# A change to a kernel

A Trainium2 kernel in raw Bass. Each change is traced through the code before it is run; then its result is given, and at the end why.

## The inputs

From the reference program:

~~~python
kernel_name = 'mk_dlrm_tower_d1_rec_r8_f53d0b'
~~~

The reference program's inputs, by name, type and shape:

~~~text
dense_ctx: float32 [2048, 16]
ids: int32 [2048, 40]
tbl_0: float32 [12500, 32]
tbl_1: float32 [1000, 32]
tbl_2: float32 [12500, 32]
tbl_3: float32 [12500, 32]
tbl_4: float32 [1250, 32]
tbl_5: float32 [1250, 32]
tbl_6: float32 [12500, 32]
tbl_7: float32 [1250, 32]
tbl_8: float32 [12500, 32]
tbl_9: float32 [1000, 32]
tbl_10: float32 [12500, 32]
tbl_11: float32 [125000, 32]
tbl_12: float32 [125000, 32]
tbl_13: float32 [125000, 32]
tbl_14: float32 [1000, 32]
tbl_15: float32 [1250, 32]
tbl_16: float32 [1250, 32]
tbl_17: float32 [1250, 32]
tbl_18: float32 [1250, 32]
tbl_19: float32 [1000, 32]
tbl_20: float32 [125000, 32]
tbl_21: float32 [125000, 32]
tbl_22: float32 [12500, 32]
tbl_23: float32 [125000, 32]
tbl_24: float32 [1000, 32]
tbl_25: float32 [12500, 32]
tbl_26: float32 [1000, 32]
tbl_27: float32 [1250, 32]
tbl_28: float32 [12500, 32]
tbl_29: float32 [1000, 32]
tbl_30: float32 [12500, 32]
tbl_31: float32 [1000, 32]
tbl_32: float32 [1000, 32]
tbl_33: float32 [12500, 32]
tbl_34: float32 [12500, 32]
tbl_35: float32 [1000, 32]
tbl_36: float32 [1250, 32]
tbl_37: float32 [12500, 32]
tbl_38: float32 [1250, 32]
tbl_39: float32 [1000, 32]
W_top1: float32 [796, 512]
b_top1: float32 [512]
W_top2: float32 [512, 256]
b_top2: float32 [256]
W_top3: float32 [256, 1]
L0_rec_W: float32 [780, 32, 32]
~~~

## The kernel

This version passes the check below. Lines that stand in the diff are not repeated here, as marked.

~~~python
import numpy as np
import concourse.bass as bass
from concourse import mybir
from contextlib import ExitStack
FP32 = mybir.dt.float32
BF16 = mybir.dt.bfloat16
INT32 = mybir.dt.int32
INT16 = mybir.dt.int16
ALU = mybir.AluOpType
ACT = mybir.ActivationFunctionType
P = 128
BATCH, FIELDS, DIM = 2048, 40, 32
DENSE, HID1, HID2 = 16, 512, 256
PAIRS = FIELDS * (FIELDS - 1) // 2
TB = 512
TILES = BATCH // TB
BT = TB // P
PER = P // DIM
CHUNKS = FIELDS // PER
HOT = 3
HOT_FIELDS = (1, 9, 14, 19, 24, 26, 29, 31, 32, 35, 39, 4)
FIELD = HOT_FIELDS + tuple(f for f in range(FIELDS) if f not in HOT_FIELDS)
VOCAB = {f: 1250 if f == 4 else 1000 for f in HOT_FIELDS}
COLD = CHUNKS - HOT
def row_blocks(c, s):
    return -(-VOCAB[FIELD[PER * c + s]] // P)
# ... lines 27 to 65 stand in the diff
T_SLOTS = 3
ONEHOT_SLOTS = 4
ROW_SLOTS = 6
def pair(i, j):
# ... lines 70 to 122 stand in the diff
def ends_job(kind, n, c, k):
    return (kind == "turn" or (kind == "hot" and k == ROW_BLOCKS[c] - 1)
            or (kind == "hid1" and k == Z_BLOCKS - 1)
            or (kind == "hid2" and k == HID1 // P - 1) or (kind == "out" and k == HID2 // P - 1))
JOBS = [(kind, n, c) for kind, n, c, k in PLAN if ends_job(kind, n, c, k)]
JOB = {job: x for x, job in enumerate(JOBS)}
# ... lines 129 to 139 stand in the diff
        for r in range(Z_SLOTS):
            pick[p, r, PER * r + p // DIM] = 1.0
    pick_dense = np.zeros((DIM, PER, P // PER), np.float32)
    for d in range(DENSE):
        pick_dense[d, d // PER, PER * DENSE_SLOT + d % PER] = 1.0
    rows = (np.arange(P)[:, None] + P * np.arange(max(ROW_BLOCKS))[None, :]).astype(np.float32)
    return {"ident": np.eye(P, dtype=np.float32), "pick": pick, "pick_dense": pick_dense, "rows": rows}
def lay_out(inputs):
    ids = np.asarray(inputs["ids"])
    hot = np.zeros((P, BLOCKS_BEFORE[HOT], PER, DIM), np.float32)
    for c in range(HOT):
        for s in range(PER):
            table = np.asarray(inputs[f"tbl_{FIELD[PER * c + s]}"])
            padded = np.zeros((P * ROW_BLOCKS[c], DIM), np.float32)
            padded[:len(table)] = table
            hot[:, BLOCKS_BEFORE[c]:BLOCKS_BEFORE[c + 1], s] = padded.reshape(ROW_BLOCKS[c], P, DIM).transpose(1, 0, 2)
    pairs = np.asarray(inputs["L0_rec_W"])
# ... lines 157 to 172 stand in the diff
    dense[:DENSE] = np.asarray(inputs["dense_ctx"]).T
    out = {"ids": ids, "hot_ids": np.ascontiguousarray(ids[:, list(HOT_FIELDS)].T.astype(np.int16)),
           "hot": hot.reshape(P, -1), "pairs": w, "dense": dense, "w1": w1,
           "w2": np.ascontiguousarray(np.asarray(inputs["W_top2"]).reshape(-1, P, HID2).transpose(1, 0, 2)),
           "w3": np.ascontiguousarray(np.asarray(inputs["W_top3"]).reshape(-1, P).T),
           "b1": np.ascontiguousarray(np.asarray(inputs["b_top1"]).reshape(-1, P).T),
           "b2": np.ascontiguousarray(np.asarray(inputs["b_top2"]).reshape(-1, P).T)}
    out |= {f"tbl_{f}": np.ascontiguousarray(inputs[f"tbl_{f}"]) for f in FIELD[HOT * PER:]}
    return out
def dlrm_tower_kernel(nc, x, out):
    ids_v = x["ids"].rearrange("(t p) f -> p t f", p=P)
    out_v = out.rearrange("(t b) o -> t o b", b=TB)
    ctx = ExitStack()
    with ctx:
        def sb(name, shape, dt=FP32):
            return ctx.enter_context(nc.sbuf_tensor(name, shape, dt))
        def pb(name, shape):
            return ctx.enter_context(nc.psum_tensor(name, shape, FP32))
        def sem(name):
            return ctx.enter_context(nc.semaphore(name))
        et_hot = [sb(f"et_hot{c}", [P, BATCH]) for c in range(HOT)]
        et_even = [sb(f"et_even{c}", [P, TB]) for c in range(COLD)]
        w = sb("w", [P, len(W_AT), P])
        prod = sb("prod", [P, PROD_SLOTS, PER, TB])
        pick = sb("pick_sb", [P, Z_SLOTS, P // PER])
        pick_dense = sb("pick_dense_sb", [DIM, PER, P // PER])
        ident = sb("ident_sb", [P, P])
        z_hot = sb("z_hot", [P, TILES, TB])
        rows = sb("rows", [P, ROW_SLOTS, BT, P])
        dense = sb("dense", [DIM, BATCH])
        ids_all = sb("ids_all", [P, TILES * BT, FIELDS], INT32)
        row_number = sb("row_number", [P, max(ROW_BLOCKS)])
        w3 = sb("w3", [P, HID2 // P])
        b1 = sb("b1", [P, HID1 // P])
        b2 = sb("b2", [P, HID2 // P])
        with ExitStack() as early:
            raw = early.enter_context(nc.sbuf_tensor("raw", [P, BLOCKS_BEFORE[HOT], PER, DIM], FP32))
            ids16 = [early.enter_context(nc.sbuf_tensor(f"ids16_{x}", [P, HOT * PER, TB], INT16)) for x in range(2)]
            piece = early.enter_context(nc.sbuf_tensor("piece", [P, PIECES, BLOCKS_BEFORE[HOT], PER, DIM], BF16))
            onehot = early.enter_context(nc.sbuf_tensor("onehot", [P, ONEHOT_SLOTS, PER, TB], BF16))
        et_odd = [sb(f"et_odd{c}", [P, TB]) for c in range(COLD)]
        w1 = sb("w1", [P, Z_BLOCKS, HID1])
        w2 = sb("w2", [P, HID1 // P, HID2])
        z = sb("z", [P, 2, COLD_BLOCKS, TB])
        h1 = sb("h1", [P, HID1 // P, TB])
        h2 = sb("h2", [P, HID2 // P, TB])
        y = sb("y", [1, TB])
# ... lines 220 to 233 stand in the diff
        rest_made = sem("rest_made")
        mid_made = sem("mid_made")
        lo_made = sem("lo_made")
        onehot_made = sem("onehot_made")
        onehot_used = sem("onehot_used")
        t_ready = sem("t_ready")
        prod_made = sem("prod_made")
        prod_used = sem("prod_used")
        z_taken = sem("z_taken")
        aux_filled = sem("aux_filled")
        aux_taken = sem("aux_taken")
        y_stored = sem("y_stored")
        block = ctx.enter_context(nc.Block())
        GATHERS = 16 * PER * BT
        def et(n, c):
            if c < HOT:
                return et_hot[c][:, n * TB:(n + 1) * TB]
            return (et_odd if n % 2 else et_even)[c - HOT][:, :]
        def made_by(n, c):
            return JOB["hot" if c < HOT else "turn", n, c] + 1
        def turns_to(n, c):
# ... lines 255 to 260 stand in the diff
            return TILES * NH + n * NC
        def last_bank(x):
# ... lines 263 to 282 stand in the diff
            for n in range(2, TILES):
                for c in range(HOT):
                    sp.wait_ge(onehot_made, HOT_STEP[n - 2, c, ROW_BLOCKS[c] - 1] + 1)
                    load_ids16(n, c)
            sp.wait_ge(onehot_used, len(HOT_STEPS))
            sp.dma_start(w1[:, :, :], x["w1"]).then_inc(mlp_loaded, 16)
            sp.dma_start(w2[:, :, :], x["w2"]).then_inc(mlp_loaded, 16)
            for n in range(TILES):
                sp.wait_ge(aux_taken, (JOB["out", n, 0] if n < TILES - 1 else len(JOBS) + 6) + 1)
                sp.dma_start(out_v[n], y[:, :]).then_inc(y_stored, 16)
# ... lines 293 to 300 stand in the diff
                        before = q - ROW_SLOTS
                        pool.wait_ge(aux_filled, FILLS["turn", before // COLD, HOT + before % COLD])
                    for s in range(PER):
                        field = FIELD[PER * c + s]
                        for b in range(BT):
                            nc.gpsimd.indirect_dma_start(
                                rows[:, q % ROW_SLOTS, b, s * DIM:(s + 1) * DIM], None, x[f"tbl_{field}"],
                                bass.IndirectOffsetOnAxis(ap=ids_all[:, n * BT + b, field:field + 1], axis=0),
# ... lines 309 to 330 stand in the diff
            for kind, n, c, k in PLAN:
                if kind == "z":
                    if n in Z_LAST:
                        take_z(*Z_LAST[n], n)
                elif kind == "t" or not ends_job(kind, n, c, k):
                    continue
# ... lines 337 to 348 stand in the diff
                        act.wait_ge(mlp_loaded, 16 * 5)
                    act.wait_ge(aux_filled, FILLS[kind, n, c])
                    nc.scalar.activation(h1[:, c, :], aux_ps[:, :], ACT.Relu,
                                         bias=b1[:, c:c + 1]).then_inc(aux_taken, 1)
                elif kind == "hid2":
                    act.wait_ge(aux_filled, FILLS[kind, n, c])
                    nc.scalar.activation(h2[:, c, :], aux_ps[:, :], ACT.Relu,
                                         bias=b2[:, c:c + 1]).then_inc(aux_taken, 1)
                else:
                    act.wait_ge(aux_filled, FILLS[kind, n, c])
                    if n > 0:
                        act.wait_ge(y_stored, 16 * n)
                    nc.scalar.activation(y[:, :], aux_ps[0:1, :], ACT.Copy).then_inc(aux_taken, 1)
            fills = len(FILLS)
            for m in range(HID1 // P):
                act.wait_ge(aux_filled, fills + m + 1)
                nc.scalar.activation(h1[:, m, :], last_bank(m), ACT.Relu, bias=b1[:, m:m + 1]).then_inc(aux_taken, 1)
            for m in range(HID2 // P):
                act.wait_ge(aux_filled, fills + HID1 // P + m + 1)
                nc.scalar.activation(h2[:, m, :], last_bank(HID1 // P + m), ACT.Relu,
                                     bias=b2[:, m:m + 1]).then_inc(aux_taken, 1)
            act.wait_ge(aux_filled, fills + HID1 // P + HID2 // P + 1)
            act.wait_ge(y_stored, 16 * (TILES - 1))
# ... lines 372 to 383 stand in the diff
                if k == 0:
                    dve.wait_ge(ids16_loaded[n % 2][c], 16 * (n // 2 + 1))
                if j >= ONEHOT_SLOTS:
                    dve.wait_ge(onehot_used, j - ONEHOT_SLOTS + 1)
                first = min(s for s in range(PER) if k < row_blocks(c, s))
                nc.vector.tensor_scalar(onehot[:, j % ONEHOT_SLOTS, first:PER, :],
# ... lines 390 to 418 stand in the diff
        @block.tensor
        def _(pe):
# ... lines 421 to 428 stand in the diff
                        if k < row_blocks(c, s):
                            last = nc.tensor.matmul(
                                aux_ps[s * DIM:(s + 1) * DIM, :],
                                piece[:, part, BLOCKS_BEFORE[c] + k, s, :], onehot[:, j % ONEHOT_SLOTS, s, :],
                                start=(k == 0 and part == 0),
                                stop=(k == row_blocks(c, s) - 1 and part == PIECES - 1),
# ... lines 435 to 462 stand in the diff
                        pe.wait_ge(pick_loaded, 32)
                        pe.wait_ge(dense_loaded, 16)
                    if block_ == 0:
                        for a in range(PER):
# ... lines 467 to 478 stand in the diff
                if q == 0:
                    pe.wait_ge(ident_loaded, 16)
                pe.wait_ge(aux_taken, JOB["turn", n, c])
                pe.wait_ge(gathered[q % ROW_SLOTS], GATHERS * (q // ROW_SLOTS + 1))
                for b in range(BT):
# ... lines 484 to 494 stand in the diff
                                        start=(t == 0), stop=(t == HID2 // P - 1))
            for kind, n, c, k in PLAN:
                if kind == "hot":
                    look_up(n, c, k)
                elif kind == "t":
                    transform(n)
                elif kind == "z":
                    sum_products(n)
                elif kind == "turn":
                    turn(n, c)
                else:
                    if k == 0:
                        pe.wait_ge(aux_taken, JOB[kind, n, c])
# ... lines 508 to 531 stand in the diff
            last.then_inc(aux_filled, 1)
def kernel(**inputs):
    import concourse.bacc as bacc
    from concourse.bass_utils import run_bass_kernel_spmd
    nc = bacc.Bacc("TRN2", target_bir_lowering=False, num_devices=1, dynamic_dma_scratch_size=SCRATCH)
    arrays = {f"in_{name}": a for name, a in lay_out(inputs).items()}
    arrays |= {f"const_{name}": a for name, a in constants().items()}
    args = {name.split("_", 1)[1]: nc.dram_tensor(name, a.shape, mybir.dt.from_np(a.dtype), kind="ExternalInput").ap()
            for name, a in arrays.items()}
    out = nc.dram_tensor("out", (BATCH, 1), FP32, kind="ExternalOutput").ap()
    dlrm_tower_kernel(nc, args, out)
    r = run_bass_kernel_spmd(nc, [arrays], core_ids=[0])
    return r.results[0]["out"]
~~~

## The check

Each version is built for the chip and then run in the instruction-level simulator with its race detector on. The run must end, and the outputs must be finite and agree with the reference within bounds. A version can fail by a data race, a semaphore race, a deadlock, NaN or inf, wrong values, a read of memory that it has not written, or a refusal by the build. The simulator fills memory that was never written with NaN and refuses most reads of bytes that still belong to an earlier tile. The race detector takes semaphore waits and drains, with what follows from them, as order. Queue order serves between TensorE's matmuls and transposes, except in the row-tile case below; on another engine it does not order a compute instruction's write after an earlier compute instruction's read, whatever the distance. It also counts as data races, when nothing orders them, two engines on one PSUM bank and 32-partition quadrant, reads included; two matmuls from different row tiles of one tiling mode into one bank and quadrant; and two Pool instructions in which different Q7 cores both read or both write the same 16 partitions, the cores being counted from each operand's start partition. A wait on an engine's compute instruction covers its earlier compute instructions. Most reads of SBUF or PSUM bytes last written under another tensor's name are refused, padding included.

## Change 1, to the kernel above

~~~diff
--- before.py
+++ after.py
@@ -27,39 +27,36 @@
 ROW_BLOCKS = [max(row_blocks(c, s) for s in range(PER)) for c in range(HOT)]
 BLOCKS_BEFORE = [sum(ROW_BLOCKS[:c]) for c in range(HOT + 1)]
 PIECES = 3
-SHARED = ((0, 1), (3, 4), (5, 6), (7, 8))
-FLIPPED = {second: first for first, second in SHARED}
 Z_SLOTS = P // (PER * PER)
-HOT_GROUPS = [(c, m) for c in range(HOT) for m in range(c + 1)]
-def cold_groups():
-    out = []
-    for c in range(HOT, CHUNKS):
-        off = [(c, m) for m in range(c)]
-        out += [(c, c)] + off if c in FLIPPED else off + [(c, c)]
-    return out
-COLD_GROUPS = cold_groups()
+DENSE_SLOT = Z_SLOTS - 1
+FOUR = ((0, 1, 2, 3), (0, 1, 3, 2), (2, 3, 0, 1), (2, 3, 1, 0))
+ORDER = {c: FOUR[c % 4] for c in range(8)} | {8: (0, 1, 2, 3), 9: (3, 2, 1, 0)}
+def off_group(c, m):
+    return [((c, m, a), a) for a in range(PER)]
+def inner_groups(c):
+    if c in (3, 7):
+        x0, x1, x2, x3 = range(c - 3, c + 1)
+        return [[((x0, x0, 0), 0), ((x0, x0, 1), 1), ((x2, x2, 2), 2), ((x2, x2, 3), 3)],
+                [((x0, x0, 2), 3), ((x1, x1, 3), 2), ((x2, x2, 0), 1), ((x3, x3, 1), 0)],
+                [((x1, x1, 0), 0), ((x1, x1, 1), 1), ((x3, x3, 2), 2), ((x3, x3, 3), 3)]]
+    if c == 9:
+        return [[((8, 8, 0), 0), ((8, 8, 1), 1), ((8, 8, 2), 2), ((9, 9, 3), 3)],
+                [((9, 9, 2), 1), ((9, 9, 1), 0)]]
+    return []
+def rights(c, m, a):
+    return ORDER[c][ORDER[c].index(a) + 1:] if c == m else tuple(range(PER))
+HOT_GROUPS, COLD_GROUPS = [], []
+for chunk in range(CHUNKS):
+    groups, block_0 = (HOT_GROUPS, 0) if chunk < HOT else (COLD_GROUPS, 1)
+    for left in range(chunk):
+        used = len({place for _, _, place in groups})
+        groups.append((chunk, off_group(chunk, left), (block_0 + used // Z_SLOTS, used % Z_SLOTS)))
+    for x, units in enumerate(inner_groups(chunk)):
+        used = len({place for _, _, place in groups}) - (x == 1)
+        groups.append((chunk, units, (block_0 + used // Z_SLOTS, used % Z_SLOTS)))
 NH, NC = len(HOT_GROUPS), len(COLD_GROUPS)
-def z_slots():
-    at = {}
-    for groups, block in ((HOT_GROUPS, 0), (COLD_GROUPS, 1)):
-        used = 0
-        for c, m in groups:
-            if c == m and FLIPPED.get(c) is not None:
-                at[c, m] = at[FLIPPED[c], FLIPPED[c]]
-            else:
-                at[c, m] = (block + used // Z_SLOTS, used % Z_SLOTS)
-                used += 1
-    return at
-Z_AT = z_slots()
-Z_BLOCKS = 1 + max(b for b, _ in Z_AT.values())
+Z_BLOCKS = 1 + max(place[0] for _, _, place in COLD_GROUPS)
 COLD_BLOCKS = Z_BLOCKS - 1
-DENSE_SLOT = Z_SLOTS - 1
-def lefts(c, m):
-    if c != m:
-        return [0, 1, 2, 3]
-    return [3, 2, 1] if c in FLIPPED else [0, 1, 2]
-def pair_valid(c, m, a, s):
-    return c != m or (s < a if c in FLIPPED else s > a)
 W_AT = {(c, m): c * (c + 1) // 2 + m for c in range(CHUNKS) for m in range(c + 1)}
 SCRATCH = 4096
 PROD_SLOTS = 4
@@ -70,53 +67,49 @@
     return i * FIELDS - i * (i + 1) // 2 + j - i - 1
 def work():
     plan, groups = [], []
-    def group(n, c, m):
-        groups.append((n, c, m))
+    def group(n, of):
+        groups.append((n, of))
         plan.append(("t", len(groups) - 1, 0, 0))
         if len(groups) > 1:
             plan.append(("z", len(groups) - 2, 0, 0))
-    open_groups, since, turned = [], 0, 0
+    open_groups = []
     for n in range(TILES):
         for c in range(HOT):
-            for k in range(ROW_BLOCKS[c]):
-                plan.append(("hot", n, c, k))
-                since += 1
-                if since >= 4 and open_groups and (n, c) > (0, HOT - 1) and k < ROW_BLOCKS[c] - 1:
-                    group(*open_groups.pop(0))
-                    since = 0
+            plan.extend(("hot", n, c, k) for k in range(ROW_BLOCKS[c]))
             if open_groups:
                 group(*open_groups.pop(0))
-                since = 0
-            jobs = n * HOT + c + 1
-            if jobs % 2 == 0 and turned < COLD - 2:
-                plan.append(("turn", 0, HOT + turned, 0))
-                turned += 1
-            open_groups += [(n, c, m) for m in range(c + 1)]
-    for x in open_groups:
-        group(*x)
+            open_groups += [(n, of) for of in HOT_GROUPS if of[0] == c]
+    for x, of in enumerate(open_groups):
+        if x == 1:
+            plan.append(("turn", 0, HOT, 0))
+        group(*of)
     for n in range(TILES):
-        steps = steps_of(n, turned)
-        for k, (c, m) in enumerate(COLD_GROUPS):
-            group(n, c, m)
+        steps = steps_of(n)
+        for k, of in enumerate(COLD_GROUPS):
+            group(n, of)
             plan.extend(steps[k])
     plan.append(("z", len(groups) - 1, 0, 0))
     return plan, groups
-def steps_of(n, turned):
+TURN_AT = {0: 4, 8: 5, 13: 6, 20: 7, 28: 8, 37: 9}
+HID1_FROM = ((1, 2, 3, 4, 5, 6, 7), (9, 9, 10, 10, 11, 11, 12), (14, 14, 15, 16, 17, 18, 19),
+             (21, 22, 23, 24, 25, 26, 27))
+HID2_FROM = ((29, 30, 31, 32), (33, 34, 35, 36))
+OUT_FROM = (38, 39)
+def steps_of(n):
     steps = [[] for _ in range(NC)]
-    turns = {0: (n, HOT + 4), 8: (n, HOT + 5), 16: (n, HOT + 6),
-             24: (n + 1, HOT), 32: (n + 1, HOT + 1), 41: (n + 1, HOT + 2), 45: (n + 1, HOT + 3)}
-    for k, (of, c) in turns.items():
-        if of < TILES and (of > 0 or c >= HOT + turned):
-            steps[k].append(("turn", of, c, 0))
+    for k, c in TURN_AT.items():
+        steps[k].append(("turn", n, c, 0))
+    if n + 1 < TILES:
+        steps[45].append(("turn", n + 1, HOT, 0))
     if n > 0:
-        for m in range(HID1 // P):
-            for t in range(Z_BLOCKS):
-                steps[8 * m + 1 + t].append(("hid1", n - 1, m, t))
-        for m in range(HID2 // P):
-            for t in range(HID1 // P):
-                steps[33 + 4 * m + t].append(("hid2", n - 1, m, t))
-        for t in range(HID2 // P):
-            steps[42 + t].append(("out", n - 1, 0, t))
+        for m, at in enumerate(HID1_FROM):
+            for t, k in enumerate(at):
+                steps[k].append(("hid1", n - 1, m, t))
+        for m, at in enumerate(HID2_FROM):
+            for t, k in enumerate(at):
+                steps[k].append(("hid2", n - 1, m, t))
+        for t, k in enumerate(OUT_FROM):
+            steps[k].append(("out", n - 1, 0, t))
     return steps
 PLAN, GROUPS = work()
 NG = len(GROUPS)
@@ -129,11 +122,15 @@
 FILLS = {job: x + 1 for x, job in enumerate(j for j in JOBS if j[0] != "hot")}
 HOT_STEPS = [(n, c, k) for kind, n, c, k in PLAN if kind == "hot"]
 HOT_STEP = {x: j for j, x in enumerate(HOT_STEPS)}
-Z_OF = [(n, Z_AT[c, m][0]) for n, c, m in GROUPS]
+Z_OF = [(n, of[2][0]) for n, of in GROUPS]
 Z_ENDS = sorted((max(g for g in range(NG) if Z_OF[g] == x), x) for x in set(Z_OF))
 Z_ORDER = {x: k for k, (_, x) in enumerate(Z_ENDS)}
 Z_LAST = {g: x for g, x in Z_ENDS}
-IN_BLOCK = {x: [g for g in range(NG) if Z_OF[g] == x] for x in set(Z_OF)}
+def in_column(block_of, a):
+    return [g for g in range(NG) if Z_OF[g] == block_of and a in [col for _, col in GROUPS[g][1][1]]]
+PAIRS_BEFORE = [sum(len(GROUPS[x][1][1]) // 2 for x in range(g)) for g in range(NG + 1)]
+Z_FIRST = [g == 0 or Z_OF[g] != Z_OF[g - 1] for g in range(NG)]
+COLUMN = {(x, a): in_column(x, a) for x in set(Z_OF) for a in range(PER)}
 def constants():
     pick = np.zeros((P, Z_SLOTS, P // PER), np.float32)
     for p in range(P):
@@ -157,16 +154,13 @@
     top1 = np.asarray(inputs["W_top1"])
     w = np.zeros((P, len(W_AT), P), np.float32)
     w1 = np.zeros((P, Z_BLOCKS, HID1), np.float32)
-    for (c, m), at in W_AT.items():
-        block, slot = Z_AT[c, m]
-        for a in lefts(c, m):
-            for s in range(PER):
-                if not pair_valid(c, m, a, s):
-                    continue
+    for _, units, (block, slot) in HOT_GROUPS + COLD_GROUPS:
+        for (c, m, a), col in units:
+            for s in rights(c, m, a):
                 i, j = FIELD[PER * m + a], FIELD[PER * c + s]
                 one = pairs[pair(i, j)] if i < j else pairs[pair(j, i)].T
-                w[a * DIM:(a + 1) * DIM, at, s * DIM:(s + 1) * DIM] = one
-                w1[a * DIM + PER * slot + s, block] = top1[pair(min(i, j), max(i, j))]
+                w[a * DIM:(a + 1) * DIM, W_AT[c, m], s * DIM:(s + 1) * DIM] = one
+                w1[col * DIM + PER * slot + s, block] = top1[pair(min(i, j), max(i, j))]
     for d in range(DENSE):
         w1[d // PER * DIM + PER * DENSE_SLOT + d % PER, 0] = top1[PAIRS + d]
     dense = np.zeros((DIM, BATCH), np.float32)
@@ -220,14 +214,15 @@
         t_ps = [pb(f"t_ps{s}", [P, 2, TB]) for s in range(T_SLOTS)]
         z_ps = pb("z_ps", [P, TB])
         aux_ps = pb("aux_ps", [P, TB])
-        ids_loaded = sem("ids_loaded")
-        raw_loaded = [sem(f"raw_loaded{c}") for c in range(HOT)]
+        ids_loaded = [sem(f"ids_loaded{n}") for n in range(TILES)]
+        first_loaded = [sem(f"first_loaded{x}") for x in range(2)]
+        raw_loaded = {c: sem(f"raw_loaded{c}") for c in range(1, HOT)}
         ids16_loaded = [[sem(f"ids16_loaded{n}_{c}") for c in range(HOT)] for n in range(2)]
         numbers_loaded = sem("numbers_loaded")
         pick_loaded = sem("pick_loaded")
         ident_loaded = sem("ident_loaded")
         dense_loaded = sem("dense_loaded")
-        w_loaded = [sem(f"w_loaded{c}") for c in range(CHUNKS)]
+        w_loaded = {c: sem(f"w_loaded{c}") for c in range(1, CHUNKS)}
         mlp_loaded = sem("mlp_loaded")
         gathered = [sem(f"gathered{r}") for r in range(ROW_SLOTS)]
         hi_made = sem("hi_made")
@@ -255,6 +250,7 @@
             return n * COLD + c - HOT + 1
         def blocks_of(c):
             return slice(BLOCKS_BEFORE[c], BLOCKS_BEFORE[c + 1])
+        FIRST = [slice(0, ROW_BLOCKS[0] // 2), slice(ROW_BLOCKS[0] // 2, ROW_BLOCKS[0])]
         def z_place(n, b):
             return z_hot[:, n, :] if b == 0 else z[:, n % 2, b - 1, :]
         def groups_before(n):
@@ -263,20 +259,31 @@
             return t_ps[x // 2][:, x % 2, :]
         @block.sync
         def _(sp):
-            sp.dma_start(ids_all[:, :, :], ids_v).then_inc(ids_loaded, 16)
             def load_ids16(n, c):
                 fields = slice(c * PER, (c + 1) * PER)
                 sp.dma_start(ids16[n % 2][:, fields, :],
                              x["hot_ids"][fields, n * TB:(n + 1) * TB].partition_broadcast(P),
                              ).then_inc(ids16_loaded[n % 2][c], 16)
+            def load_w(first, last):
+                at = slice(W_AT[first, 0], W_AT[last, last] + 1)
+                sp.dma_start(w[:, at, :], x["pairs"][:, at, :]).then_inc(w_loaded[last], 16)
             load_ids16(0, 0)
-            sp.dma_start(row_number[:, :], x["rows"]).then_inc(numbers_loaded, 16)
-            for c in range(1, HOT):
-                load_ids16(0, c)
-            sp.dma_start(ident[:, :], x["ident"]).then_inc(ident_loaded, 16)
+            sp.dma_start(raw[:, blocks_of(1)].rearrange("p k s d -> p (k s d)"),
+                         x["hot"][:, BLOCKS_BEFORE[1] * P:BLOCKS_BEFORE[2] * P]).then_inc(raw_loaded[1], 16)
+            load_ids16(0, 1)
+            sp.dma_start(raw[:, blocks_of(2)].rearrange("p k s d -> p (k s d)"),
+                         x["hot"][:, BLOCKS_BEFORE[2] * P:BLOCKS_BEFORE[3] * P]).then_inc(raw_loaded[2], 16)
+            load_ids16(0, 2)
+            load_w(0, 1)
+            load_w(2, 2)
+            sp.dma_start(pick[:, :, :], x["pick"]).then_inc(pick_loaded, 16)
+            sp.dma_start(pick_dense[:, :, :], x["pick_dense"]).then_inc(pick_loaded, 16)
+            sp.dma_start(dense[:, :], x["dense"]).then_inc(dense_loaded, 16)
             for c in range(HOT):
                 load_ids16(1, c)
-            sp.dma_start(dense[:, :], x["dense"]).then_inc(dense_loaded, 16)
+            sp.dma_start(ident[:, :], x["ident"]).then_inc(ident_loaded, 16)
+            for c in range(3, CHUNKS):
+                load_w(c, c)
             sp.dma_start(b1[:, :], x["b1"]).then_inc(mlp_loaded, 16)
             sp.dma_start(b2[:, :], x["b2"]).then_inc(mlp_loaded, 16)
             sp.dma_start(w3[:, :], x["w3"]).then_inc(mlp_loaded, 16)
@@ -293,8 +300,11 @@
             sp.wait_ge(y_stored, 16 * TILES)
         @block.gpsimd
         def _(pool):
-            pool.wait_ge(ids_loaded, 16)
             for n in range(TILES):
+                pool.dma_start(ids_all[:, n * BT:(n + 1) * BT, :], ids_v[:, n * BT:(n + 1) * BT, :],
+                               ).then_inc(ids_loaded[n], 16)
+            for n in range(TILES):
+                pool.wait_ge(ids_loaded[n], 16)
                 for c in range(HOT, CHUNKS):
                     q = turns_to(n, c) - 1
                     if q >= ROW_SLOTS:
@@ -309,22 +319,22 @@
                             ).then_inc(gathered[q % ROW_SLOTS], 16)
         @block.scalar
         def _(act):
-            for c in range(HOT):
-                at = slice(BLOCKS_BEFORE[c] * P, BLOCKS_BEFORE[c + 1] * P)
-                act.dma_start(raw[:, blocks_of(c)].rearrange("p k s d -> p (k s d)"),
-                              x["hot"][:, at]).then_inc(raw_loaded[c], 16)
-            act.dma_start(pick[:, :, :], x["pick"]).then_inc(pick_loaded, 16)
-            act.dma_start(pick_dense[:, :, :], x["pick_dense"]).then_inc(pick_loaded, 16)
-            for c in range(CHUNKS):
-                at = slice(W_AT[c, 0], W_AT[c, c] + 1)
-                act.dma_start(w[:, at, :], x["pairs"][:, at, :]).then_inc(w_loaded[c], 16)
-            def split(c):
-                act.wait_ge(raw_loaded[c], 16)
-                nc.scalar.activation(piece[:, 0, blocks_of(c)], raw[:, blocks_of(c)], ACT.Copy).then_inc(hi_made, 1)
-                act.wait_ge(rest_made, c + 1)
-                nc.scalar.activation(piece[:, 1, blocks_of(c)], raw[:, blocks_of(c)], ACT.Copy).then_inc(mid_made, 1)
-            split(0)
-            split(1)
+            for half in range(2):
+                act.dma_start(raw[:, FIRST[half]].rearrange("p k s d -> p (k s d)"),
+                              x["hot"][:, FIRST[half].start * P:FIRST[half].stop * P]).then_inc(first_loaded[half], 16)
+            act.dma_start(row_number[:, :], x["rows"]).then_inc(numbers_loaded, 16)
+            def split_hi(at, loaded):
+                act.wait_ge(loaded, 16)
+                nc.scalar.activation(piece[:, 0, at], raw[:, at], ACT.Copy).then_inc(hi_made, 1)
+            def split_mid(at, part):
+                act.wait_ge(rest_made, part + 1)
+                nc.scalar.activation(piece[:, 1, at], raw[:, at], ACT.Copy).then_inc(mid_made, 1)
+            split_hi(FIRST[0], first_loaded[0])
+            split_hi(FIRST[1], first_loaded[1])
+            split_mid(FIRST[0], 0)
+            split_mid(FIRST[1], 1)
+            split_hi(blocks_of(1), raw_loaded[1])
+            split_mid(blocks_of(1), 2)
             def take_z(n, b, g):
                 act.wait_ge(prod_used, g + 1)
                 nc.scalar.activation(z_place(n, b), z_ps[:, :], ACT.Copy).then_inc(z_taken, 1)
@@ -337,12 +347,13 @@
                 elif kind == "hot":
                     act.wait_ge(onehot_used, HOT_STEP[n, c, k] + 1)
                     nc.scalar.activation(et(n, c), aux_ps[:, :], ACT.Copy).then_inc(aux_taken, 1)
-                    if n == 0 and c + 2 < HOT:
-                        split(c + 2)
+                    if n == 0 and c == 0:
+                        split_hi(blocks_of(2), raw_loaded[2])
+                        split_mid(blocks_of(2), 3)
                 elif kind == "turn":
                     act.wait_ge(aux_filled, FILLS[kind, n, c])
                     if n >= 2:
-                        act.wait_ge(prod_made, 2 * groups_before(n - 1))
+                        act.wait_ge(prod_made, PAIRS_BEFORE[groups_before(n - 1)])
                     nc.scalar.activation(et(n, c), aux_ps[:, :], ACT.Copy).then_inc(aux_taken, 1)
                 elif kind == "hid1":
                     if n == 0 and c == 0:
@@ -372,12 +383,12 @@
             nc.scalar.activation(y[:, :], aux_ps[0:1, :], ACT.Copy).then_inc(aux_taken, 1)
         @block.vector
         def _(dve):
-            def split(c):
-                dve.wait_ge(hi_made, c + 1)
-                nc.vector.tensor_tensor(raw[:, blocks_of(c)], raw[:, blocks_of(c)], piece[:, 0, blocks_of(c)],
-                                        ALU.subtract).then_inc(rest_made, 1)
-                dve.wait_ge(mid_made, c + 1)
-                nc.vector.tensor_tensor(piece[:, 2, blocks_of(c)], raw[:, blocks_of(c)], piece[:, 1, blocks_of(c)],
+            def split_rest(at, part):
+                dve.wait_ge(hi_made, part + 1)
+                nc.vector.tensor_tensor(raw[:, at], raw[:, at], piece[:, 0, at], ALU.subtract).then_inc(rest_made, 1)
+            def split_lo(at, part):
+                dve.wait_ge(mid_made, part + 1)
+                nc.vector.tensor_tensor(piece[:, 2, at], raw[:, at], piece[:, 1, at],
                                         ALU.subtract).then_inc(lo_made, 1)
             def compare(j):
                 n, c, k = HOT_STEPS[j]
@@ -390,29 +401,38 @@
                                         ids16[n % 2][:, c * PER + first:(c + 1) * PER, :],
                                         row_number[:, k:k + 1], None, ALU.is_equal).then_inc(onehot_made, 1)
             def products(g):
-                n, c, m = GROUPS[g]
-                units = len(lefts(c, m))
+                n, (c, units, _) = GROUPS[g]
                 dve.wait_ge(aux_taken, made_by(n, c))
                 if g >= PROD_SLOTS:
                     dve.wait_ge(prod_used, g - PROD_SLOTS + 1)
-                for half in range(2):
-                    many = min(2, units - 2 * half)
-                    dve.wait_ge(t_ready, 2 * g + half + 1)
-                    nc.vector.tensor_tensor(
-                        prod[:, g % PROD_SLOTS, 2 * half:2 * half + many, :],
-                        t_ps[(2 * g + half) % T_SLOTS][:, 0:many, :],
-                        et(n, c).unsqueeze(1).to_broadcast([P, many, TB]), ALU.mult).then_inc(prod_made, 1)
+                for half in range(len(units) // 2):
+                    two = [chunk for (chunk, _, _), _ in units[2 * half:2 * half + 2]]
+                    ps = t_ps[(PAIRS_BEFORE[g] + half) % T_SLOTS]
+                    to = prod[:, g % PROD_SLOTS, 2 * half:2 * half + 2, :]
+                    dve.wait_ge(t_ready, PAIRS_BEFORE[g] + half + 1)
+                    if two[0] == two[1]:
+                        last = nc.vector.tensor_tensor(
+                            to, ps[:, :, :], et(n, two[0]).unsqueeze(1).to_broadcast([P, 2, TB]), ALU.mult)
+                    else:
+                        nc.vector.tensor_tensor(to[:, 0, :], ps[:, 0, :], et(n, two[0]), ALU.mult)
+                        last = nc.vector.tensor_tensor(to[:, 1, :], ps[:, 1, :], et(n, two[1]), ALU.mult)
+                    last.then_inc(prod_made, 1)
             dve.wait_ge(numbers_loaded, 16)
-            split(0)
+            compare(0)
+            split_rest(FIRST[0], 0)
+            compare(1)
+            split_lo(FIRST[0], 0)
+            split_rest(FIRST[1], 1)
+            compare(2)
+            split_lo(FIRST[1], 1)
             ahead = ONEHOT_SLOTS - 1
-            for j in range(ahead):
-                compare(j)
             for kind, n, c, k in PLAN:
                 if kind == "hot":
                     j = HOT_STEP[n, c, k] + ahead
                     if j < len(HOT_STEPS):
                         if HOT_STEPS[j][0] == 0 and HOT_STEPS[j][1] > 0 and HOT_STEPS[j][2] == 0:
-                            split(HOT_STEPS[j][1])
+                            split_rest(blocks_of(HOT_STEPS[j][1]), HOT_STEPS[j][1] + 1)
+                            split_lo(blocks_of(HOT_STEPS[j][1]), HOT_STEPS[j][1] + 1)
                         compare(j)
                 elif kind == "t":
                     products(n)
@@ -421,8 +441,10 @@
             def look_up(n, c, k):
                 j = HOT_STEP[n, c, k]
                 if k == 0:
-                    pe.wait_ge(lo_made, c + 1)
+                    pe.wait_ge(lo_made, c + 1 if c == 0 else c + 2)
                     pe.wait_ge(aux_taken, JOB["hot", n, c])
+                if k == FIRST[1].start and c == 0 and n == 0:
+                    pe.wait_ge(lo_made, 2)
                 pe.wait_ge(onehot_made, j + 1)
                 for part in range(PIECES):
                     for s in range(PER):
@@ -435,28 +457,26 @@
                                 tile_position=(0, s * DIM))
                 last.then_inc(onehot_used, 1)
             def transform(g):
-                n, c, m = GROUPS[g]
-                if g == 0 or GROUPS[g - 1][:2] != (n, c):
+                n, (c, units, _) = GROUPS[g]
+                if g == 0 or (GROUPS[g - 1][0], GROUPS[g - 1][1][0]) != (n, c):
                     pe.wait_ge(aux_taken, made_by(n, c))
                     if n == 0:
                         pe.wait_ge(w_loaded[c], 16)
-                units = lefts(c, m)
-                for u, a in enumerate(units):
+                for u, ((right, m, a), _) in enumerate(units):
                     half = u // 2
-                    if u % 2 == 0 and 2 * g + half >= T_SLOTS:
-                        pe.wait_ge(prod_made, 2 * g + half - T_SLOTS + 1)
+                    at = PAIRS_BEFORE[g] + half
+                    if u % 2 == 0 and at >= T_SLOTS:
+                        pe.wait_ge(prod_made, at - T_SLOTS + 1)
                     rows_a = slice(a * DIM, (a + 1) * DIM)
-                    last = nc.tensor.matmul(t_ps[(2 * g + half) % T_SLOTS][:, u % 2, :], w[rows_a, W_AT[c, m], :],
+                    last = nc.tensor.matmul(t_ps[at % T_SLOTS][:, u % 2, :], w[rows_a, W_AT[right, m], :],
                                             et(n, m)[rows_a, :], start=True, stop=True,
                                             tile_position=(a * DIM, 0))
-                    if u % 2 == 1 or u == len(units) - 1:
+                    if u % 2 == 1:
                         last.then_inc(t_ready, 1)
             def sum_products(g):
-                n, c, m = GROUPS[g]
-                block_, slot = Z_AT[c, m]
-                inside = IN_BLOCK[n, block_]
-                pe.wait_ge(prod_made, 2 * g + 2)
-                if g == inside[0]:
+                n, (c, units, (block_, slot)) = GROUPS[g]
+                pe.wait_ge(prod_made, PAIRS_BEFORE[g + 1])
+                if Z_FIRST[g]:
                     if Z_ORDER[n, block_] > 0:
                         pe.wait_ge(z_taken, Z_ORDER[n, block_])
                     if n == 0 and block_ == 0:
@@ -467,12 +487,12 @@
                             nc.tensor.matmul(z_ps[a * DIM:(a + 1) * DIM, :], pick_dense[:, a, :],
                                              dense[:, n * TB:(n + 1) * TB], start=True, stop=False,
                                              tile_position=(0, a * DIM))
-                for u, a in enumerate(lefts(c, m)):
-                    with_a = [x for x in inside if a in lefts(*GROUPS[x][1:])]
+                for u, (_, col) in enumerate(units):
+                    column = COLUMN[(n, block_), col]
                     last = nc.tensor.matmul(
-                        z_ps[a * DIM:(a + 1) * DIM, :], pick[:, slot, :], prod[:, g % PROD_SLOTS, u, :],
-                        start=(block_ > 0 and g == with_a[0]), stop=(g == with_a[-1]),
-                        tile_position=(0, a * DIM))
+                        z_ps[col * DIM:(col + 1) * DIM, :], pick[:, slot, :], prod[:, g % PROD_SLOTS, u, :],
+                        start=(block_ > 0 and g == column[0]), stop=(g == column[-1]),
+                        tile_position=(0, col * DIM))
                 last.then_inc(prod_used, 1)
             def turn(n, c):
                 q = turns_to(n, c) - 1
@@ -484,11 +504,23 @@
                     last = nc.tensor.transpose(aux_ps[:, b * P:(b + 1) * P], rows[:, q % ROW_SLOTS, b, :],
                                                ident[:, :])
                 last.then_inc(aux_filled, 1)
-            def hid1(n, m, t, to):
-                return nc.tensor.matmul(to, w1[:, t, m * P:(m + 1) * P], z_place(n, t),
+            def hid1(n, m, t):
+                for q in range(PER):
+                    at = slice(m * P + q * DIM, m * P + (q + 1) * DIM)
+                    last = nc.tensor.matmul(aux_ps[q * DIM:(q + 1) * DIM, :], w1[:, t, at], z_place(n, t),
+                                            start=(t == 0), stop=(t == Z_BLOCKS - 1), tile_position=(0, q * DIM))
+                return last
+            def hid2(m, t):
+                for q in range(PER):
+                    at = slice(m * P + q * DIM, m * P + (q + 1) * DIM)
+                    last = nc.tensor.matmul(aux_ps[q * DIM:(q + 1) * DIM, :], w2[:, t, at], h1[:, t, :],
+                                            start=(t == 0), stop=(t == HID1 // P - 1), tile_position=(0, q * DIM))
+                return last
+            def last_hid1(m, t):
+                return nc.tensor.matmul(last_bank(m), w1[:, t, m * P:(m + 1) * P], z_place(TILES - 1, t),
                                         start=(t == 0), stop=(t == Z_BLOCKS - 1))
-            def hid2(m, t, to):
-                return nc.tensor.matmul(to, w2[:, t, m * P:(m + 1) * P], h1[:, t, :],
+            def last_hid2(m, t):
+                return nc.tensor.matmul(last_bank(HID1 // P + m), w2[:, t, m * P:(m + 1) * P], h1[:, t, :],
                                         start=(t == 0), stop=(t == HID1 // P - 1))
             def out_row(t):
                 return nc.tensor.matmul(aux_ps[0:1, :], w3[:, t:t + 1], h2[:, t, :],
@@ -508,24 +540,22 @@
                         if kind == "hid1" and c == 0:
                             pe.wait_ge(mlp_loaded, 16 * 5)
                             pe.wait_ge(z_taken, Z_ORDER[n, Z_BLOCKS - 1] + 1)
-                    last = (hid1(n, c, k, aux_ps[:, :]) if kind == "hid1" else
-                            hid2(c, k, aux_ps[:, :]) if kind == "hid2" else out_row(k))
+                    last = hid1(n, c, k) if kind == "hid1" else hid2(c, k) if kind == "hid2" else out_row(k)
                     if ends_job(kind, n, c, k):
                         last.then_inc(aux_filled, 1)
-            n = TILES - 1
-            pe.wait_ge(prod_made, 2 * NG)
+            pe.wait_ge(prod_made, PAIRS_BEFORE[NG])
             for m in range(HID1 // P):
                 for t in range(Z_BLOCKS):
                     if m == 0 and t == Z_BLOCKS - 1:
                         pe.wait_ge(z_taken, len(Z_ENDS))
-                    last = hid1(n, m, t, last_bank(m))
+                    last = last_hid1(m, t)
                 last.then_inc(aux_filled, 1)
-            for m in range(HID2 // P):
-                for t in range(HID1 // P):
-                    if m == 0:
-                        pe.wait_ge(aux_taken, len(JOBS) + t + 1)
-                    last = hid2(m, t, last_bank(HID1 // P + m))
-                last.then_inc(aux_filled, 1)
+            for t in range(HID1 // P):
+                pe.wait_ge(aux_taken, len(JOBS) + t + 1)
+                for m in range(HID2 // P):
+                    last = last_hid2(m, t)
+                    if t == HID1 // P - 1:
+                        last.then_inc(aux_filled, 1)
             for t in range(HID2 // P):
                 pe.wait_ge(aux_taken, len(JOBS) + HID1 // P + t + 1)
                 last = out_row(t)
~~~

### Trace

1. Hunks in order.
 - Tables: `SHARED`/`FLIPPED`/`Z_AT`/`lefts`/`pair_valid` give way to `ORDER`, `inner_groups`, `rights` and groups `(chunk, units, place)`.
 - Plan: `TURN_AT`, `HID1_FROM`, `HID2_FROM` and `OUT_FROM` place the jobs on `aux_ps`.
 - `PAIRS_BEFORE`, `Z_FIRST` and `COLUMN` replace `2 * g` and `IN_BLOCK`.
 - `lay_out`: `w` and `w1` follow the units.
 - Semaphores: `ids_loaded[n]`, `first_loaded`, and dicts for `raw_loaded` and `w_loaded`.
 - SP, Pool, ACT: loads move between queues.
 - ACT/DVE: chunk 0 is split in halves.
 - DVE: `products` works by pairs, possibly with two right chunks.
 - PE: the `lo_made` waits, `transform`, `sum_products`, column-tiled `hid1`/`hid2`, and the tail.

2. Group counts. Hot chunk 0 has none, chunk 1 one, chunk 2 two, so NH=3. Cold off-diagonals are 3+4+5+6+7+8+9=42, and inner groups 3+3+2=8, so NC=50. Chunk 3 has k=0..5, 4: 6..9, 5: 10..14, 6: 15..20, 7: 21..30, 8: 31..38, 9: 39..49. Three inner groups share a place, so 47 cold places fill blocks 1..6. Z_BLOCKS=7 matches the seven entries in each `HID1_FROM` row.

3. Is every pair counted once? With order (0,1,2,3), x0 needs a=0,1,2. With (0,1,3,2), x1 needs 0,1,3. x2 needs 2,3,0 and x3 needs 2,3,1. The three inner lists hold exactly those twelve units. Chunk 8 gives 0,1,2 and chunk 9, order (3,2,1,0), gives 3,2,1. All appear.

4. Can two groups sharing a slot collide in a z row? Column 0 has rights {1,2,3} from (x0,0) and {0} from (x3,1). Column 1 has {2,3} and {1}. Column 2 has {3,0,1} and {2}. Column 3 has {0,1} and {3}. For chunk 9, column 0 has {1,2,3} and {0}, and column 1 has {2,3} and {1,0}. All are disjoint. Unused parts of `w` stay zero from `np.zeros`, so the other product contributes zero. `w1[col * DIM + PER * slot + s, block]` names the same row as the matmul at `col`.

5. Accumulation in `z_ps`. Places never go back: `used - 1` at x==1 repeats the preceding place, so blocks are contiguous and `Z_FIRST` fires once each. Block 0 starts by the dense matmul in each quadrant; other blocks start at `g == column[0]`, per column. The Trainium skill's PSUM page says the first matmul's clear covers the bank over the written quadrants only, so starting one column leaves the others. The last group has two units, in columns 1 and 0; columns 2 and 3 stop earlier through their own `COLUMN` lists. ACT reads after `prod_used` g+1, which covers them.

6. Are weights present for inner groups? `load_w(0, 1)` increments `w_loaded[1]` and covers W_AT[0,0]. There is no key 0, and no group has c=0. Chunk 3 reads diagonals 0..3, chunk 7 reads 4..7, chunk 9 reads 8 and 9; each key was waited on by that chunk's own first group in tile 0, or by chunk 1's for diagonal 0.

7. `t_ps` rotation. Pair index `at` uses slot at%3. For at=3, PE waits `prod_made` ≥1; for pair 200, ≥198. Row tiles differ by `a`, so two unordered writes into one bank would race. Each unit of a pair has its own bank (`u % 2`), and reuse is ordered by PE → `t_ready` → DVE → `prod_made`. With differing chunks only the second multiply increments, and the wait covers the first. Every group has 4 or 2 units, so `u % 2 == 1` signals each pair. Total pairs: 12·2 + 4·(49·2+1) = 420 = `PAIRS_BEFORE[NG]`.

8. Product operands: one PSUM input, one SBUF input, legal on VectorE. Are both right chunks made? `made_by(n, c)` names the highest chunk; jobs are taken in order, so earlier chunks are included. For two units only `prod` 0 and 1 are written and read.

9. Turns: 4 at step 0 (needed by 6), 5 at 8 (10), 6 at 13 (15), 7 at 20 (21), 8 at 28 (31), 9 at 37 (39), next tile's 3 at 45. For tile 0, chunk 3 turns in the hot tail: ten pops leave two of twelve hot groups, so x==1 exists. Overwriting `et` two tiles later waits for `PAIRS_BEFORE[groups_before(n - 1)]`, all pairs of tile n-2, which also implies PE's transforms ended.

10. Do jobs overlap on `aux_ps`? hid1 occupies 1–7, 9–12, 14–19, 21–27; hid2 29–32, 33–36; out 38–39; turns 0, 8, 13, 20, 28, 37, 45. None overlaps, and each starts with `aux_taken` ≥ its job number. Four 32-column matmuls with `start=(t == 0)` each clear their own quadrant. All have K=128, so no row tile differs. hid1 waits for block 6 of its tile, whose `z` entry is planned after step 0's `t` and before step 1.

11. Splits: could the three engines lock? ACT makes hi 1, hi 2, mid 1 (rest ≥1), mid 2 (rest ≥2), hi 3, mid 3 (rest ≥3), then the plan. DVE does rest 1, lo 1, rest 2, lo 2, and at plan index 5 rest 3 and lo 3 before `compare(8)`, which needs `onehot_used` 5. PE reaches that with lo 1, then lo 2 at k=4. Chunk 2's hi 4 follows ACT's first hot copy; DVE needs it at index 13, after `compare(15)` wants `onehot_used` 12. PE gets there with lo 3 and one `aux_taken`. No cycle. The in-place `raw` write follows hi by its wait; ACT's later read follows rest through `rest_made`, DVE's through `mid_made`.

12. Moved loads. The Pool queue fills `ids_all` per tile, each slice with its own semaphore, awaited before its gathers. `row_number` goes by ACT; DVE waits `numbers_loaded`. Halves of `raw` span columns 0–511 and 512–1023, whole rows of 128. Does the smaller SWDGE scratch bear the four added copies? Each has 512 runs, about 32 per engine; the Trainium skill does not say how a 4096-byte setting is divided, so a small doubt stays.

13. `et_odd` overlays early buffers. Its first write, turn (1,3), waits for `aux_filled` from PE, which has passed all `onehot_made` and `lo_made` waits. Reads of `raw`, `ids16` and `piece` are therefore finished.

14. Tail: hid2 with t outer accumulates into two separate banks; each t waits for `len(JOBS) + t + 1`, so h1[t] is written. Signals come at t=3, m=0 then m=1, the order ACT expects. Blocks 0..5 were already awaited at block 6's start; block 6 waits for `len(Z_ENDS)`.

15. Weighing: no fault found. The riskiest new access is the reuse of `t_ps` banks by other row tiles under irregular pairs, closed by `pe.wait_ge(prod_made, at - T_SLOTS + 1)`. The version is expected to pass.

Verdict before the run: it passes the check (chance of passing: 89 in 100).

### Result

The version passed the check. It also gave the right result on a Trainium2 chip.

## Why change 1 passed

A near version failed with a semaphore race:

~~~text
SemaphoreRace: PE (I-5300) waits for semaphore $141 prod_made >= 122, which can be met by DVE (I-2305) (incremented it to 121), DVE (I-2308) (incremented it to 122) and also by DVE (I-2305) (incremented it to 121), DVE (I-2313) (incremented it to 124): on hardware the wait may pass after either.
~~~

From that version to this one (the hunks that bear on the fault; 3 others are left out):

~~~diff
--- before.py
+++ after.py
@@ -129,4 +129,5 @@
 def in_column(block_of, a):
     return [g for g in range(NG) if Z_OF[g] == block_of and a in [col for _, col in GROUPS[g][1][1]]]
+PAIRS_BEFORE = [sum(len(GROUPS[x][1][1]) // 2 for x in range(g)) for g in range(NG + 1)]
 Z_FIRST = [g == 0 or Z_OF[g] != Z_OF[g - 1] for g in range(NG)]
 COLUMN = {(x, a): in_column(x, a) for x in set(Z_OF) for a in range(PER)}
@@ -407,12 +406,9 @@
                 if g >= PROD_SLOTS:
                     dve.wait_ge(prod_used, g - PROD_SLOTS + 1)
-                for half in range(2):
+                for half in range(len(units) // 2):
                     two = [chunk for (chunk, _, _), _ in units[2 * half:2 * half + 2]]
-                    ps = t_ps[(2 * g + half) % T_SLOTS]
+                    ps = t_ps[(PAIRS_BEFORE[g] + half) % T_SLOTS]
                     to = prod[:, g % PROD_SLOTS, 2 * half:2 * half + 2, :]
-                    if not two:
-                        dve.sem_inc(prod_made, 1)
-                        continue
-                    dve.wait_ge(t_ready, pairs_to(g, half))
+                    dve.wait_ge(t_ready, PAIRS_BEFORE[g] + half + 1)
                     if two[0] == two[1]:
                         last = nc.vector.tensor_tensor(
@@ -469,8 +465,9 @@
                 for u, ((right, m, a), _) in enumerate(units):
                     half = u // 2
-                    if u % 2 == 0 and 2 * g + half >= T_SLOTS:
-                        pe.wait_ge(prod_made, 2 * g + half - T_SLOTS + 1)
+                    at = PAIRS_BEFORE[g] + half
+                    if u % 2 == 0 and at >= T_SLOTS:
+                        pe.wait_ge(prod_made, at - T_SLOTS + 1)
                     rows_a = slice(a * DIM, (a + 1) * DIM)
-                    last = nc.tensor.matmul(t_ps[(2 * g + half) % T_SLOTS][:, u % 2, :], w[rows_a, W_AT[right, m], :],
+                    last = nc.tensor.matmul(t_ps[at % T_SLOTS][:, u % 2, :], w[rows_a, W_AT[right, m], :],
                                             et(n, m)[rows_a, :], start=True, stop=True,
                                             tile_position=(a * DIM, 0))
@@ -479,5 +476,5 @@
             def sum_products(g):
                 n, (c, units, (block_, slot)) = GROUPS[g]
-                pe.wait_ge(prod_made, 2 * g + 2)
+                pe.wait_ge(prod_made, PAIRS_BEFORE[g + 1])
                 if Z_FIRST[g]:
                     if Z_ORDER[n, block_] > 0:
~~~

The place most easily broken is the two-unit group that ends each tile. It makes one pair of products where every other group makes two, yet PE waits on `prod_made` by count.

`for half in range(len(units) // 2):` keeps it right. Each pair ends in one VectorE multiply that carries `last.then_inc(prod_made, 1)`, and the waits count with `PAIRS_BEFORE`.

The near version looped over two halves and filled the missing one with `dve.sem_inc(prod_made, 1)`. Recounted there, group 60 raises the semaphore to 121 and 122, group 61 to 123, and the filler to 124. So I-2313 is likely that filler. The wait for 122 is likely `2 * g + 2` at g=60, though `2 * g + half - T_SLOTS + 1` at g=62 gives 122 too. The message shows 121 plus I-2313 meeting the wait without I-2308, so PE could go on before group 60's second pair of products was complete.

The rule is in the message, and the Trainium skill's PSUM page gives the ground: an increment by a sequencer-only instruction waits for dispatch of earlier work, not completion. The passing version still waits for 122 at group 60, but only completed multiplies can supply it.

The trace in hindsight. The forecast was right. Step 7 decided it: one signal per pair, and 12·2 + 4·(49·2+1) = 420 for the final wait, which recounts correctly. It did not ask which increments can meet a given wait, the risk that the near version shows; its remark that the second multiply carries the increment is only part of the answer. The other counts checked, 50 cold groups, 47 places and blocks 1 to 6, also hold. The build and simulator run, and separately the run on the chip, settle step 12's doubt about the 4096-byte scratch for these copies.

To carry over. When groups of work become unequal in size, check that every increment counted by a wait rides on the engine instruction whose result is awaited or on a later compute instruction of that engine, or comes behind a wait or an explicit drain that covers that work, that every other increment is ordered after the wait or after the increments that the wait counts, and that producer and waits use the same running count; a filler increment by the sequencer that is ordered after neither can stand in for unfinished work.
